# A change to a kernel

A Trainium2 kernel in raw Bass. Each change is traced through the code before it is run; then its result is given, and at the end why.

## The inputs

From the reference program:

~~~python
kernel_name = 'mk_xattn_seq_d4_seqx_r8_5eef44'
~~~

The reference program's inputs, by name, type and shape:

~~~text
x: float32 [4, 256, 256]
ctx_1024: float32 [4, 1601, 128]
pos_1xS: int32 [1, 256]
mask_BxS2_bk0: bool [4, 1601]
mask_BxS_ik0: int32 [4, 256]
L0_xattn_ln_q_g: float32 [256]
L0_xattn_ln_q_b: float32 [256]
L0_xattn_Wq: float32 [256, 1024]
L0_xattn_Wkv: float32 [128, 2048]
L0_xattn_Wo: float32 [1024, 256]
L0_xattn_attn_gate: float32 [1]
L0_xattn_ln_ff_g: float32 [256]
L0_xattn_ln_ff_b: float32 [256]
L0_xattn_W1: float32 [256, 1024]
L0_xattn_W2: float32 [1024, 256]
L0_xattn_ff_gate: float32 [1]
L1_xattn_W_mem: float32 [256, 128]
L1_xattn_W_gate: float32 [256, 512]
L1_xattn_b_gate: float32 [256]
L1_xattn_norm_w: float32 [256]
L2_xattn_ln_in_w: float32 [256]
L2_xattn_ln_post_attn_w: float32 [256]
L2_xattn_ln_post_cross_w: float32 [256]
L2_xattn_v_qkv: float32 [256, 768]
L2_xattn_l_qkv: float32 [256, 768]
L2_xattn_v_dense: float32 [256, 256]
L2_xattn_l_dense: float32 [256, 256]
L2_xattn_cq_w: float32 [256, 128]
L2_xattn_ckv_w: float32 [128, 256]
L2_xattn_cdense_w: float32 [128, 256]
L2_xattn_v_gate: float32 [256, 688]
L2_xattn_v_up: float32 [256, 688]
L2_xattn_v_down: float32 [688, 256]
L2_xattn_l_gate: float32 [256, 688]
L2_xattn_l_up: float32 [256, 688]
L2_xattn_l_down: float32 [688, 256]
L3_xattn_W_mem: float32 [256, 128]
L3_xattn_W_gate: float32 [256, 512]
L3_xattn_b_gate: float32 [256]
L3_xattn_norm_w: float32 [256]
~~~

## The kernel

This version passes the check below. Parts that the changes do not touch are left out, as marked.

~~~python
from contextlib import ExitStack
import numpy as np
import concourse.bass as bass
from concourse import mybir
F32 = mybir.dt.float32
F32R = mybir.dt.float32r
I32 = mybir.dt.int32
U8 = mybir.dt.uint8
ACT = mybir.ActivationFunctionType
ALU = mybir.AluOpType
AX = mybir.AxisListType
P = 128
B, NT, D = 4, 256, 256
TT = NT // P
DC = D // P
S2, M = 1601, 128
KT = -(-S2 // P)
SK = KT * P
HALF, QUART = SK // 2, SK // 4
LAST = S2 - (KT - 1) * P
H0, HD0 = 16, 64
PAIRS = H0 // 2
DUOS = PAIRS // 2
VT = -(-KT // 2)
VS = 4
FF = 1024
H2, HD2, HC2 = 16, 16, 8
FI, FIP = 688, 768
NEG = -1e30
# ... lines 30 to 36 stand in the diff
R_CROSS = R_SELF + 16
N_R = R_CROSS + 16
C_ID, C_ONES, C_SELS, C_SELC, C_COS, C_SIN = 0, 1, 2, 3, 4, 6
N_C, N_CR = 8, 4
# ... lines 41 to 102 left out
        self.handle, self.per, self.primed = handle, per, int(primed)
    def at(self, turn, n=None):
        n = self.per if n is None else n
        assert n > 0 or self.primed
        return turn * self.per + (n + self.primed)
def program(nc, io):
    with ExitStack() as ctx:
        top = [nc.sbuf_base]
        def place(name, shape, dt, where):
            size = int(np.prod(shape[1:])) * (1 if dt == U8 else 4)
            off = -(-where[0] // 64) * 64
            where[0] = off + size
            return nc.alloc_sbuf_tensor_at(name, shape, dt, offset=off)
# ... lines 116 to 119 left out
        def sig(name, per=1, primed=False):
            return Signal(ctx.enter_context(nc.semaphore(name)), per, primed)
        cr = sb("const_r", [P, N_R, P], F32R)
        cc = sb("const_f", [P, N_CR, P])
# ... lines 124 to 132 left out
        cosT, sinT = sb("cos_t", [P, NT]), sb("sin_t", [P, NT])
# ... lines 134 to 139 left out
        prob = sb("probs", [P, 4, 512])
        x0 = sb("x_in", [P, TT, D])
        xa, xb, xn = sb("x_a", [P, TT, D]), sb("x_b", [P, TT, D]), sb("x_normed", [P, TT, D])
# ... lines 143 to 153 left out
        base = top[0]
# ... lines 155 to 160 left out
        assert a[0] == base + 26624
        side(1, "v", [P, KT, 2 * P], F32)
        a[0] = base + MEMORY_END
# ... lines 164 to 167 left out
        maskb = place("mask_ints", [P, SK], I32, [a[0]])
        mrow = place("mask_row", [P, SK], F32, [a[0] + 4 * SK])
# ... lines 170 to 175 stand in the diff
        wraw = place("w_pair", [P, 3, P], F32, a)
        whi = [place(f"w_pair_hi{s}", [P, 3, P], F32R, a) for s in range(2)]
        wlo = [place(f"w_pair_lo{s}", [P, 3, P], F32R, a) for s in range(2)]
        wvraw = place("w_duo", [P, 2 * P], F32, a)
# ... lines 180 to 190 stand in the diff
        w2 = place("w_ff2", [P, FF // P, D], F32, f)
        gt = place("gelu_t", [P, FF // P, NT], F32, f)
# ... lines 193 to 199 left out
        assert f[0] <= base + MEMORY_END
# ... lines 201 to 203 left out
        cx = place("ctx_heads_t", [P, 4, NT], F32, c)
# ... lines 205 to 227 left out
        hv, hl = place("h_v", [P, 6, NT], F32, g), place("h_l", [P, 6, NT], F32, g)
# ... lines 229 to 232 left out
        wcd = place("w_cd", [P, 4, D], F32, w)
# ... lines 234 to 240 left out
        X = [psum("x0", 1024), psum("x1", 1024)]
        ST = [psum("st0", 512), psum("st1", 512)]
        PV = psum("pv", 512)
        MI = psum("mi", 512)
        weights_in, first_in = sig("weights_in"), sig("first_in", 48)
        const_in, const_r, const_t = sig("const_in"), sig("const_r", 3), sig("const_trig_ready", 3)
        batch_in, rows_in, w_ff_in, w_l2_in, w_mlp_in = (sig(n, p) for n, p in (
            ("batch_in", 4 * 16), ("ctx_rows_in", 16), ("w_ff_in", 32), ("w_l2_in", 5 * 16), ("w_mlp_in", 32)))
        out_stored = sig("out_stored", 16, primed=True)
# ... lines 250 to 256 stand in the diff
        x_in, xt_mm, xt_read = sig("x_in", 6), sig("xt_mm", 6), sig("xt_read", 6)
        x0_in, x0t_mm, x0t_read = sig("x0_normed"), sig("x0_t_mm"), sig("x0_t_read")
        w_in, w_split, wv_in, wv_split = sig("w_in", 16), sig("w_split", 2), sig("wv_in", 16), sig("wv_split", 2)
        q_mm, q_hi, q_lo, q_dup = sig("q_mm"), sig("q_hi", 2, primed=True), sig("q_lo", primed=True), sig("q_dup")
        k_mm, k_hi, k_lo, k_one = sig("k_mm", 2), sig("k_hi", 4), sig("k_lo", 2), sig("k_one", 2)
        v_mm, v_read = sig("v_mm", VT), sig("v_read", VT)
        max_mm, max_read = sig("max_mm", 8), sig("max_read", 8, primed=True)
        nmax, nmax_t, shift_set = sig("nmax"), sig("nmax_t"), sig("shift_set")
        st_mm, p_exp, pv_mm = sig("st_mm", KT), sig("p_exp", KT, primed=True), sig("pv_mm", KT, primed=True)
        add_pool = sig("add_pool", KT - 1, primed=True)
        pv_out, sum_mm, recip, norm = sig("pv_out", primed=True), sig("sum_mm", primed=True), sig("recip", primed=True), sig("norm")
        wo_mm, ff1_mm, gelu, ff2_mm = sig("wo_mm"), sig("ff1_mm", 2), sig("gelu", 2), sig("ff2_mm")
# ... lines 269 to 273 left out
        qk_mm, qk_read, v2_mm, v2_read = sig("qk_mm", 2), sig("qk_read", 2, primed=True), sig("v2_mm"), sig("v2_read")
        self_init = sig("self_init", 8)
        kq_mm, kq_read, blk_mm, ms_read = sig("kq_mm"), sig("kq_read", primed=True), sig("blk_mm"), sig("ms_read", primed=True)
        nms_t, ss_set, ss_mm, ps_exp, pvs_mm = sig("nms_t"), sig("ss_set", primed=True), sig("ss_mm", 2), sig("ps_exp", 2, primed=True), sig("pvs_mm", primed=True)
        cn_read, cn_sum = sig("cn_read", primed=True), sig("cn_sum", 2)
        cxm_ready, dense_mm = sig("cxm_ready", 2), sig("dense_mm")
        ck_mm, kn_read, kn_low, cv_mm, cv_read = sig("ck_mm", 4), sig("kn_read", 4), sig("kn_low", 4), sig("cv_mm", 4), sig("cv_read", 4)
        vx_init, qb_init, cq_mm, cq_read = sig("vx_init", 6), sig("qb_init", 3), sig("cq_mm"), sig("cq_read")
# ... lines 282 to 288 stand in the diff
            for s in signals:
                assert s.primed
# ... lines 291 to 294 left out
            return bass.ds(i, n)
# ... lines 296 to 301 stand in the diff
            return max(1, kt)
# ... lines 303 to 308 left out
        def slot(n):
            return prob[:, n % 8] if n % 8 < 4 else prob2[:, n % 8 - 4]
        block = ctx.enter_context(nc.Block())
        @block.sync
        def _(sp):
            n = [0]
            def const(dst, src):
                sp.dma_start(dst, src).then_inc(const_in.handle, 16)
                n[0] += 16
            def load_early(b):
                sp.dma_start(maskb[:], io["mask"][ds(b)].rearrange("o s -> (o s)").partition_broadcast(P)).then_inc(batch_in.handle, 16)
                sp.dma_start(x0[:], io["x"][ds(b)].rearrange("o p t d -> (o p) t d")).then_inc(batch_in.handle, 16)
                sp.dma_start(tokens[:], io["tokens"][ds(b)].rearrange("o p k t -> (o p) k t")).then_inc(batch_in.handle, 16)
                sp.dma_start(tids[:], io["types"][ds(b)].rearrange("o s -> (o s)").partition_broadcast(P)).then_inc(batch_in.handle, 16)
            def load_ctx(b):
                sp.dma_start(craw[:], io["ctxT"][ds(b)].rearrange("o p s -> (o p) s")).then_inc(ctx_in.handle, 16)
            def load_rows(b):
                sp.dma_start(ctxn[:], io["ctxn"][ds(b)].rearrange("o p k m -> (o p) k m")).then_inc(rows_in.handle, 16)
            def load_pair(p):
                sp.dma_start(wraw[:], io["w0"][ds(p)].rearrange("o p k n -> (o p) k n")).then_inc(w_in.handle, 16)
            def load_duo(d):
                sp.dma_start(wvraw[:], io["w0v"][ds(d)].rearrange("o p n -> (o p) n")).then_inc(wv_in.handle, 16)
            def load_next(b, p):
                sp.wait_ge(w_split.handle, w_split.at(b * PAIRS + p - 1))
                load_pair(p)
                if p in (1, 2, 4):
                    d = p // 2 + 1
                    sp.wait_ge(wv_split.handle, wv_split.at(b * DUOS + d - 1))
                    load_duo(d)
            def first(dst, src):
                sp.dma_start(dst, src).then_inc(first_in.handle, 16)
            load_early(0)
            first(cc[:], io["const_f"][:, 0:N_CR])
            first(ck[:], io["const_k"])
            first(feat[:], io["feat"])
# ... lines 344 to 355 stand in the diff
            def body(b, more):
# ... lines 357 to 359 left out
                sp.dma_start(w1[:], io["w1"]).then_inc(w_ff_in.handle, 16)
                sp.dma_start(w2[:], io["w2"]).then_inc(w_ff_in.handle, 16)
                sp.wait_ge(norm.handle, norm.at(b * PAIRS + PAIRS - 1))
                sp.wait_ge(wo_mm.handle, wo_mm.at(b))
                for dst, name in ((wcq, "wcq"), (wcd, "wcd"), (wqk, "wqk"), (wv, "wv2"), (wd, "wd")):
                    sp.dma_start(dst[:], io[name]).then_inc(w_l2_in.handle, 16)
                sp.wait_ge(dense_mm.handle, dense_mm.at(b))
                sp.dma_start(wgu[:], io["wgu"]).then_inc(w_mlp_in.handle, 16)
                sp.dma_start(wdn[:], io["wdn"]).then_inc(w_mlp_in.handle, 16)
                if more:
                    sp.wait_ge(cd_mm.handle, cd_mm.at(b))
# ... lines 371 to 379 left out
                sp.dma_start(io["out"][ds(b)].rearrange("o p t d -> (o p) t d"), xb[:]).then_inc(out_stored.handle, 16)
# ... lines 381 to 384 left out
        def _(pool):
            prime(pool, add_pool)
            def queries(i, s):
                t = par[s]
                pool.wait_ge(q_hi.handle, q_hi.at(i))
                pool.tensor_scalar(t["qst"][0:64], r32(t["qx"][0:64]), 1.0, 0.0, ALU.mult, ALU.add)
                pool.tensor_scalar(t["qst"][64:128], r32(t["qx"][0:64]), 1.0, 0.0, ALU.mult, ALU.add)\
                    .then_inc(q_dup.handle, 1)
                pool.wait_ge(q_dup.handle, q_dup.at(i))
            def keys(i, s, j):
                t = par[s]
                pool.wait_ge(k_hi.handle, k_hi.at(i, 2 * j + 2))
                c = slice(j * HALF, (j + 1) * HALF)
                pool.tensor_scalar(t["kh1"][0:64, :, c], r32(t["kst"][0:64, :, c]), 1.0, 0.0, ALU.mult, ALU.add)\
                    .then_inc(k_one.handle, 1)
                pool.wait_ge(k_one.handle, k_one.at(i, j + 1))
            def fill_keys(s):
                for h in range(2):
                    pool.tensor_scalar(par[s]["kh1"][64:128, h, :], mrow[64:128, :], 1.0,
                                       ck[64:128, K_OH_A + h:K_OH_A + h + 1], ALU.mult, ALU.add)
            def fill_queries(s):
                for h in range(2):
                    for q in ("q2", "qx"):
                        m = pool.tensor_scalar(par[s][q][64:128, h, :], mrow[64:128, 0:NT], 0.0,
                                               ck[64:128, K_ROW96:K_ROW96 + 1], ALU.mult, ALU.add)
                return m
            def prologue(b, first):
                pool.wait_ge(var0_ready.handle, var0_ready.at(b))
                pool.tensor_tensor(rs[:, 2], rs[:, 0], rs[:, 1], ALU.pow).then_inc(rstd0_ready.handle, 1)
# ... lines 414 to 432 stand in the diff
                    pool.wait_ge(var_ready.handle, var_ready.at(b, n))
                    pool.tensor_tensor(rs[:, 2], rs[:, 0], rs[:, 1], ALU.pow).then_inc(rstd_ready.handle, 1)
                    pool.wait_ge(rstd_ready.handle, rstd_ready.at(b, n))
                def pair(p):
                    i = b * PAIRS + p
                    for n, kt in enumerate(range(1, KT)):
                        pool.wait_ge(p_exp.handle, p_exp.at(i, kt + 1))
                        if n == 0:
                            pool.wait_ge(sum_mm.handle, sum_mm.at(i, 0))
                            pool.tensor_tensor(acc[:, 0], prob[:, 0], prob[:, 1], ALU.add).then_inc(add_pool.handle, 1)
                            if p < PAIRS - 1:
                                pool.wait_ge(add_pool.handle, add_pool.at(i, 1))
                                queries(i + 1, 1 - p % 2)
                                keys(i + 1, 1 - p % 2, 0)
                        else:
                            pool.wait_ge(add_pool.handle, add_pool.at(i, n))
                            pool.tensor_tensor(acc[:, 0], acc[:, 0], prob[:, kt % 4], ALU.add).then_inc(add_pool.handle, 1)
                        if kt == 3 and p < PAIRS - 1:
                            pool.wait_ge(add_pool.handle, add_pool.at(i, n + 1))
                            keys(i + 1, 1 - p % 2, 1)
# ... lines 453 to 459 stand in the diff
                for gr in range(4):
                    pool.tensor_scalar(ks2[gr][:, S2:SK], cc[:, C_ONES, 0:SK - S2], 0.0, ck[:, K_PAD_CROSS:K_PAD_CROSS + 1], ALU.mult, ALU.add)\
# ... lines 462 to 469 left out
                pool.wait_ge(x_in.handle, x_in.at(b, 3))
# ... lines 471 to 487 left out
        def _(act):
            prime(act, sc_set, cc_read, out_stored, kq_read, q_hi, qg_read, p_exp, pv_out, p1_exp, ps_exp, pc_exp)
            for dst, name in ((wo, "wo"), (wm, "wm"), (wmT, "wmT"), (wg, "wg")):
                act.dma_start(dst[:], io[name]).then_inc(weights_in.handle, 16)
            def queries(i, s):
                act.wait_ge(q_mm.handle, q_mm.at(i))
                for h in range(2):
                    act.activation(par[s]["qx"][0:64, h], MI[64 * h:64 * h + 64, 0:NT], ACT.Copy).then_inc(q_hi.handle, 1)
            def keys(i, s, j):
                act.wait_ge(k_mm.handle, k_mm.at(i, j + 1))
                for h in range(2):
                    act.activation(
                        par[s]["kst"][0:64, h, j * HALF:(j + 1) * HALF].rearrange("p (c n) -> p c n", c=2),
                        X[j][64 * h:64 * h + 64, :].rearrange("p (c n) -> p c n", c=2)[:, :, 0:QUART],
                        ACT.Copy).then_inc(k_hi.handle, 1)
            def values(b, d, c, bank):
                k0, k1 = 2 * c, min(2 * c + 2, KT)
                act.wait_ge(v_mm.handle, v_mm.at(b * DUOS + d, c + 1))
                act.activation(par[d % 2]["v"][:, k0:k1].rearrange("p k n -> p (k n)"), bank[:, 0:(k1 - k0) * 2 * P], ACT.Copy)\
                    .then_inc(v_read.handle, 1)
            def context(b):
                act.wait_ge(ctx_in.handle, ctx_in.at(b))
                for j in range(2):
                    c = slice(j * HALF, (j + 1) * HALF)
# ... lines 512 to 524 stand in the diff
            def body(b, more):
                def pair(p):
                    i = b * PAIRS + p
                    def probs(kt):
# ... lines 529 to 535 left out
                        act.activation(prob[:, kt % 4], ST[kt % 2][:], ACT.Exp, scale=HD0 ** -0.5).then_inc(p_exp.handle, 1)
                    for k0 in range(0, KT, 2):
                        for kt in range(k0, min(k0 + 2, KT)):
                            probs(kt)
                        if p < PAIRS - 1 and k0 == 0:
                            queries(i + 1, 1 - p % 2)
                            keys(i + 1, 1 - p % 2, 0)
# ... lines 543 to 549 stand in the diff
                            act.wait_ge(w_in.handle, w_in.at(i + 2))
                            act.activation(whi[p % 2][:], wraw[:], ACT.Copy).then_inc(w_split.handle, 1)
                    act.wait_ge(pv_mm.handle, pv_mm.at(i))
                    act.activation(attn[:, p], PV[:, 0:NT], ACT.Copy).then_inc(pv_out.handle, 1)
# ... lines 554 to 564 left out
                def memory_layer(l):
# ... lines 566 to 590 left out
                    act.activation(mct[:].rearrange("p c n -> p (c n)"), (X[0][:, 0:512], PV[:])[l], ACT.Copy).then_inc(mct_ready.handle, 1)
# ... lines 592 to 603 left out
                def cross_v(j):
                    act.wait_ge(cv_mm.handle, cv_mm.at(b, j + 1))
                    k0, k1 = 4 * j, min(4 * j + 4, KT)
# ... lines 607 to 648 left out
                def cross_queries(gr):
                    act.wait_ge(qg_mm.handle, qg_mm.at(b * 4 + gr))
                    for h in range(4):
                        r = slice(32 * h, 32 * h + 32)
                        m = act.activation(qb2[gr % 3][r, h], MI[r, 0:NT], ACT.Identity, bias=ck[r, K_Q_CROSS:K_Q_CROSS + 1])
                    m.then_inc(qg_read.handle, 1)
# ... lines 655 to 659 left out
                def cross_out(gr):
                    act.wait_ge(pvc_mm.handle, pvc_mm.at(b, 2 * KT * (gr + 1)))
                    act.activation(cx[:, gr], PV[:, 0:NT], ACT.Copy).then_inc(cc_read.handle, 1)
# ... lines 663 to 678 left out
                for m in range(6):
                    i = b * 6 + m
                    act.wait_ge(gu_mm.handle, gu_mm.at(i))
                    if m >= 2:
                        act.wait_ge(hid.handle, hid.at(i - 2))
# ... lines 684 to 688 left out
        def _(pe):
            prime(pe, down_mm, sum_mm, pv_mm, pvs_mm, pvc_mm)
            def mm(out, lhsT, rhs, start=True, stop=True):
                return pe.matmul(out, lhsT, rhs, start=start, stop=stop, skip_group_check=True)
            ident, ones = cc[:, C_ID], cc[:, C_ONES]
            pe.wait_ge(first_in.handle, first_in.at(0))
            def x0_transposed(b):
                pe.wait_ge(x0_in.handle, x0_in.at(b))
                for ch in range(DC):
                    for t in range(TT):
                        o = ch * NT + t * P
                        last = pe.transpose(ST[0][:, o:o + P], xn[:, t, ch * P:(ch + 1) * P], ident)
# ... lines 701 to 706 stand in the diff
                for ch in range(DC):
                    for w, x in ((whi, xnh), (whi, xnl), (wlo, xnh)):
                        last = mm(MI[:, 0:NT], w[s][:, ch], x[:, ch], n == 0, n == 5)
                        n += 1
                last.then_inc(q_mm.handle, 1)
            def prep_k(i, s, j, b=None):
                if b is not None:
                    pe.wait_ge(cth_ready.handle, cth_ready.at(b, j + 1))
                for n, (w, x) in enumerate(((whi, cth), (wlo, cth), (whi, ctl))):
                    if b is not None and n == 2:
                        pe.wait_ge(ctl_ready.handle, ctl_ready.at(b, j + 1))
                    for ch in range(2):
                        o = j * HALF + ch * QUART
                        last = mm(X[j][:, ch * 512:ch * 512 + QUART], w[s][:, 2], x[:, o:o + QUART], n == 0, n == 2)
                last.then_inc(k_mm.handle, 1)
            def prep_v(c, bank):
                for kt in range(2 * c, min(2 * c + 2, KT)):
                    o = (kt % 2) * 2 * P
                    for n, (w, x) in enumerate(((wvhi, cth), (wvlo, cth), (wvhi, ctl))):
                        last = mm(bank[:, o:o + 2 * P], x[:, kt * P:(kt + 1) * P], w[:], n == 0, n == 2)
                last.then_inc(v_mm.handle, 1)
            def max_part(i, s, n):
# ... lines 729 to 739 left out
                for ch in range(2):
                    o = half * HALF + ch * QUART
                    last = mm(X[n % 2][:, ch * 512:ch * 512 + QUART], t["qx"][:, h, qt * P:(qt + 1) * P],
                              t["kh1"][:, h, o:o + QUART])
                last.then_inc(max_mm.handle, 1)
# ... lines 745 to 749 left out
            def first_values(b, c):
                if c == 0:
                    pe.wait_ge(wv_split.handle, wv_split.at(b * DUOS))
                if c >= 2:
                    pe.wait_ge(v_read.handle, v_read.at(b * DUOS, c - 1))
                prep_v(c, ST[c % 2])
            def first_max(b, n):
                if n == 0:
                    pe.wait_ge(krows_ready.handle, krows_ready.at(b))
                max_part(b * PAIRS, 0, n)
            def first_shifts(b):
                pe.wait_ge(q_lo.handle, q_lo.at(b * PAIRS))
# ... lines 762 to 784 stand in the diff
                    for n in range(WARM.get(k, 0)):
                        mm(ST[0][:], cr[:, R_ID], cr[:, R_SELF:R_SELF + 4].rearrange("p k n -> p (k n)"))
                    pe.wait_ge(x_in.handle, x_in.at(b, k))
                    for ch in range(DC):
                        for t in range(TT):
                            o = ch * NT + t * P
                            last = pe.transpose(X[0][:, o:o + P], src[:, t, ch * P:(ch + 1) * P], ident)
                    last.then_inc(xt_mm.handle, 1)
                def sums(i):
                    pe.wait_ge(pv_out.handle, pv_out.at(i))
                    pe.wait_ge(add_pool.handle, add_pool.at(i))
                    for h in range(2):
                        m = mm(PV[64 * h:64 * h + 64, NT:2 * NT], ones[:, 0:64], acc[:, 0, h * NT:(h + 1) * NT])
                    m.then_inc(sum_mm.handle, 1)
                def pair(p):
# ... lines 800 to 809 left out
                    def pv(kt):
                        pe.wait_ge(p_exp.handle, p_exp.at(i, kt + 1))
                        if kt == 0:
                            pe.wait_ge(pv_out.handle, pv_out.at(i, 0))
                            pe.wait_ge(recip.handle, recip.at(i, 0))
                            pe.wait_ge(v_read.handle, v_read.at(b * DUOS + p // 2))
# ... lines 816 to 824 left out
                    for k0 in range(0, KT, 2):
                        for kt in range(k0, min(k0 + 2, KT)):
                            scores(kt)
                        if k0 == 0 and p:
                            sums(i - 1)
                        if p < PAIRS - 1:
                            if k0 == 0:
                                prep_q(i + 1, 1 - s)
                                prep_k(i + 1, 1 - s, 0)
                            if k0 == 2:
# ... lines 835 to 841 stand in the diff
                                else:
                                    pe.wait_ge(v_read.handle, v_read.at(b * DUOS + d, c))
                                prep_v(c, MI)
                            if 4 <= k0 < 12:
                                max_part(i + 1, 1 - s, k0 - 4)
                                max_part(i + 1, 1 - s, k0 - 3)
                        if k0:
# ... lines 849 to 864 stand in the diff
                    if last:
                        pe.wait_ge(norm.handle, norm.at(b * PAIRS + PAIRS - 1))
# ... lines 867 to 872 stand in the diff
                pe.wait_ge(w_ff_in.handle, w_ff_in.at(b))
# ... lines 874 to 1036 left out
                def build(j):
# ... lines 1038 to 1043 left out
                    mm(MI[:, NT:2 * NT], cr[:, r + 3], qkl[m2][:, 0], False, True).then_inc(kq_mm.handle, 1)
# ... lines 1045 to 1069 left out
                for j in range(8):
# ... lines 1071 to 1096 left out
                    if j == 6:
                        pe.wait_ge(kq_read.handle, kq_read.at(b * 8 + 7))
                        pe.wait_ge(cn_read.handle, cn_read.at(b * 4 + 1))
                        mm(MI[:, 0:512], cc[:, C_SELS], cx[:, 0:2].rearrange("p k n -> p (k n)")).then_inc(cn_sum.handle, 1)
# ... lines 1101 to 1103 left out
                mm(MI[:, 0:512], cc[:, C_SELS], cx[:, 2:4].rearrange("p k n -> p (k n)")).then_inc(cn_sum.handle, 1)
# ... lines 1105 to 1117 left out
                def cross_queries(gr):
                    r = R_CROSS + 4 * gr
                    pe.wait_ge(qg_read.handle, qg_read.at(b * 4 + gr, 0))
                    if gr >= 2:
                        pe.wait_ge(sc_set.handle, sc_set.at(b * 4 + gr - 2))
                    mm(MI[:, 0:NT], cr[:, r + 2], cqh[:], True, False)
                    mm(MI[:, 0:NT], cr[:, r + 3], cql[:], False, True).then_inc(qg_mm.handle, 1)
# ... lines 1125 to 1145 left out
                def cross_pv(gr, kt):
                    for u in range(2):
                        n = 2 * KT * gr + 2 * kt + u
                        pe.wait_ge(pc_exp.handle, pc_exp.at(b, n + 1))
                        if kt == 0 and u == 0:
                            pe.wait_ge(cc_read.handle, cc_read.at(b * 4 + gr, 0))
                        for h in range(2):
                            hd = 2 * u + h
                            m = mm(PV[32 * hd:32 * hd + 32, 0:NT], vx[:, kt, VXW * (4 * gr + hd):VXW * (4 * gr + hd) + 32],
# ... lines 1155 to 1162 stand in the diff
                for gr in range(4):
                    pe.wait_ge(sc_set.handle, sc_set.at(b * 4 + gr))
                    for k0 in range(0, KT, 2):
                        if k0 == 12 and gr < 3:
                            cross_shifts(gr + 1)
                        for kt in range(k0, min(k0 + 2, KT)):
# ... lines 1169 to 1179 left out
                        if gr == 3 and k0 == 4:
                            pe.wait_ge(cc_read.handle, cc_read.at(b * 4 + 2))
                            mm(X[0][:, 0:512], cc[:, C_SELC], cx[:, 0:2].rearrange("p k n -> p (k n)"))
                            mm(X[0][:, 512:512 + NT], cc[:, C_SELC], cx[:, 2]).then_inc(cc_sum.handle, 1)
                        if k0:
                            cross_pv(gr, k0 - 2)
                            cross_pv(gr, k0 - 1)
                        elif gr:
                            cross_pv(gr - 1, KT - 1)
# ... lines 1189 to 1198 stand in the diff
                pe.wait_ge(w_mlp_in.handle, w_mlp_in.at(b))
                for k in range(6):
                    i = b * 6 + k
                    if k >= 2:
                        pe.wait_ge(hid.handle, hid.at(i - 2))
                    for gu in range(2):
                        n = 0
                        for e2, x in enumerate((xv, xl)):
                            for ch in range(DC):
# ... lines 1208 to 1218 stand in the diff
                        x0_transposed(b + 1)
                m.then_inc(down_mm.handle, 1)
                memory_layer(1, xa, 6)
# ... lines 1222 to 1224 left out
        def _(dve):
# ... lines 1226 to 1228 left out
            def link(ins):
                ins.then_inc(chain.handle, 1)
                count[0] += 1
                dve.wait_ge(chain.handle, turn[0] * chain.per + count[0])
            def ts(out, x, s1, s2, op0=ALU.mult, op1=ALU.add):
                return dve.tensor_scalar(out, x, s1, s2, op0, op1)
            def tt(out, x, y, op):
                return dve.tensor_tensor(out, x, y, op)
            C = sig("const_chain", 100)
            k = [0]
            def clink(ins):
                ins.then_inc(C.handle, 1)
                k[0] += 1
# ... lines 1242 to 1248 stand in the diff
                clink(tt(posf[:], posf[:], vmb[:], ALU.add))
                clink(ts(posf[:], posf[:], 0.0, float(NT - 1), ALU.max, ALU.min))
                for ch in range(2):
                    m = ts(onehot[:, ch], posf[:], ck[:, K_POS0 + ch:K_POS0 + ch + 1], None, ALU.is_equal, ALU.bypass)
                m.then_inc(const_t.handle, 1)
                clink(dve.tensor_copy(wckh[:], wck[:]))
                tt(wckl[:], wck[:], r32(wckh[:]), ALU.subtract)
# ... lines 1256 to 1263 stand in the diff
                ins.then_inc(pro_chain.handle, 1)
                pcount[0] += 1
# ... lines 1266 to 1270 left out
            def split_low(b, p):
                s, i = p % 2, b * PAIRS + p
                dve.wait_ge(w_split.handle, w_split.at(i, 1))
                tt(wlo[s][:], wraw[:], r32(whi[s][:]), ALU.subtract).then_inc(w_split.handle, 1)
            def split_v(b, d):
# ... lines 1276 to 1279 left out
                tt(wvlo[:], wvraw[:], r32(wvhi[:]), ALU.subtract).then_inc(wv_split.handle, 1)
            def queries(i, s):
                t = par[s]
                dve.wait_ge(q_hi.handle, q_hi.at(i))
                for h in range(2):
                    m = tt(t["q2"][0:64, h], MI[64 * h:64 * h + 64, 0:NT], r32(t["qx"][0:64, h]), ALU.subtract)
                m.then_inc(q_lo.handle, 1)
            def keys(i, s, j):
                t = par[s]
                dve.wait_ge(k_hi.handle, k_hi.at(i, 2 * j + 2))
                for h in range(2):
                    c = slice(j * HALF, (j + 1) * HALF)
                    m = tt(t["kst"][64:128, h, c].rearrange("p (c n) -> p c n", c=2),
                           X[j][64 * h:64 * h + 64, :].rearrange("p (c n) -> p c n", c=2)[:, :, 0:QUART],
                           r32(t["kst"][0:64, h, c]).rearrange("p (c n) -> p c n", c=2), ALU.subtract)
                m.then_inc(k_lo.handle, 1)
# ... lines 1296 to 1313 left out
            def mask_row(b):
                plink(ts(mrow[64:128, :], maskb[64:128, :], -1.0, valid[64:128, 1:2], ALU.add, ALU.mult))
                dve.memset(mrow[96:97, S2:SK], NEG).then_inc(batch_ready.handle, 1)
            def x0_normed(b):
# ... lines 1318 to 1320 left out
                for t in range(TT):
# ... lines 1322 to 1329 stand in the diff
                m.then_inc(x0_in.handle, 1)
            def x0_scaled(b):
# ... lines 1332 to 1336 left out
                tt(xnl[:], xnt[:], r32(xnh[:]), ALU.subtract).then_inc(x0t_read.handle, 1)
            def token_types(b):
# ... lines 1339 to 1343 left out
                tt(vmb[:, 0:NT - 1], rec[:, 0:NT - 1], rec[:, 1:NT], ALU.mult).then_inc(types_read.handle, 1)
            def context(b, j):
                c = slice(j * HALF, (j + 1) * HALF)
                dve.wait_ge(cth_ready.handle, cth_ready.at(b, j + 1))
                tt(ctl[:, c], craw[:, c], r32(cth[:, c]), ALU.subtract).then_inc(ctl_ready.handle, 1)
            dve.wait_ge(first_in.handle, first_in.at(0))
            clink(dve.memset(rs[:, 1], -0.5))
# ... lines 1351 to 1363 stand in the diff
            queries(0, 0)
            keys(0, 0, 0)
            keys(0, 0, 1)
# ... lines 1367 to 1372 stand in the diff
            def body(b, ahead):
                turn[0], count[0] = b, 0
                def normed(x, rms, k, n):
# ... lines 1376 to 1381 left out
                    m.then_inc(x_in.handle, 1)
                def rstd(x, rms, n):
# ... lines 1384 to 1393 left out
                    ts(rs[:, 0], mv[:, :, 1], EPS[n], None, ALU.add, ALU.bypass).then_inc(var_ready.handle, 1)
                    dve.wait_ge(rstd_ready.handle, rstd_ready.at(b, n))
                def normalise(p):
# ... lines 1397 to 1400 left out
                    dve.reciprocal(rec[:], PV[:, NT:2 * NT]).then_inc(recip.handle, 1)
                    dve.wait_ge(recip.handle, recip.at(i))
                    dve.wait_ge(pv_out.handle, pv_out.at(i))
                    tt(attn[:, p], attn[:, p], rec[:], ALU.mult).then_inc(norm.handle, 1)
                def pair(p):
# ... lines 1406 to 1426 left out
                    if p in (1, 3):
                        d = p // 2 + 1
                        dve.wait_ge(v_mm.handle, v_mm.at(b * DUOS + d))
# ... lines 1430 to 1433 left out
                dve.wait_ge(wo_mm.handle, wo_mm.at(b))
# ... lines 1435 to 1443 left out
                dve.scalar_tensor_tensor(xa[:].rearrange("p t d -> p (t d)"), PV[:], tgate[:, 1:2],
                                         xb[:].rearrange("p t d -> p (t d)"), ALU.mult, ALU.add).then_inc(x_in.handle, 1)
                def memory_layer(l, k):
# ... lines 1447 to 1451 left out
                    tt(q1l[:], MI[:, 0:NT], r32(q1h[:]), ALU.subtract).then_inc(q1_lo.handle, 1)
# ... lines 1453 to 1484 left out
                    tt(pct[:], PV[:, 0:NT], rec[:], ALU.mult).then_inc(pc_ready.handle, 1)
# ... lines 1486 to 1512 left out
                    if nxt is not None:
                        dve.wait_ge(v_mm.handle, v_mm.at(nxt * DUOS))
# ... lines 1515 to 1528 left out
                for m2 in range(2):
# ... lines 1530 to 1532 left out
                    tab = [w[:].rearrange("p (o n) -> p o n", o=1).to_broadcast([P, 2, NT]) for w in (cosT, sinT)]
# ... lines 1534 to 1537 left out
                    tt(qkl[m2][:], qn[:], r32(qkh[m2][:]), ALU.subtract).then_inc(qk_read.handle, 1)
# ... lines 1539 to 1549 left out
                for j in range(8):
# ... lines 1551 to 1559 left out
                    if j and j % 2 == 0:
                        dve.wait_ge(pvs_mm.handle, pvs_mm.at(i - 1))
                        dve.tensor_copy(cx[:, j // 2 - 1], PV[:, (j // 2 - 1) % 2 * NT:((j // 2 - 1) % 2 + 1) * NT]).then_inc(cn_read.handle, 1)
                scratch = acc[:].rearrange("p k n -> p (k n)")
                def over_sums(k0, k1, sums):
                    part, c = scratch[:, k0 * NT:k1 * NT], cx[:, k0:k1].rearrange("p k n -> p (k n)")
                    link(dve.reciprocal(part, sums))
                    return tt(c, c, part, ALU.mult)
                dve.wait_ge(cn_sum.handle, cn_sum.at(b, 1))
                over_sums(0, 2, MI[:]).then_inc(cxm_ready.handle, 1)
                dve.wait_ge(pvs_mm.handle, pvs_mm.at(b * 8 + 7))
                dve.tensor_copy(cx[:, 3], PV[:, NT:2 * NT]).then_inc(cn_read.handle, 1)
                dve.wait_ge(cn_sum.handle, cn_sum.at(b, 2))
                over_sums(2, 4, MI[:]).then_inc(cxm_ready.handle, 1)
# ... lines 1574 to 1584 left out
                tt(cql[:], MI[:, 0:NT], r32(cqh[:]), ALU.subtract).then_inc(cq_read.handle, 1)
# ... lines 1586 to 1598 left out
                    dve.tensor_reduce(nmx[:], mxc[:], AX.X, ALU.max, negate=True).then_inc(nmc.handle, 1)
                    dve.wait_ge(nmc.handle, nmc.at(b * 4 + gr))
# ... lines 1601 to 1611 stand in the diff
                for k in range(6):
                    i = b * 6 + k
                    dve.wait_ge(silu.handle, silu.at(i))
                    link(tt(hh[:, k % 2], sg[:, k % 2], X[k % 2][:, 512:512 + NT], ALU.mult))
                    link(tt(hv[:, k], hh[:, k % 2], vmb[:], ALU.mult))
                    tt(hl[:, k], hh[:, k % 2], hv[:, k], ALU.subtract).then_inc(hid.handle, 1)
# ... lines 1618 to 1629 left out
                tt(xa[:].rearrange("p t d -> p (t d)"), PV[:], xb[:].rearrange("p t d -> p (t d)"), ALU.add).then_inc(x_in.handle, 1)
# ... lines 1631 to 1635 left out
def layouts(v):
# ... lines 1637 to 1649 left out
    after = np.concatenate([o["types"][:, 1:], np.zeros((B, 1), np.int32)], 1)
# ... lines 1651 to 1693 left out
    wcd = np.zeros((P, 4, D), np.float32)
# ... lines 1695 to 1698 left out
def kernel(**inputs):
# ... lines 1700 to 1705 left out
    io = {k[3:]: nc.dram_tensor(k, a.shape, mybir.dt.from_np(a.dtype), kind="ExternalInput").ap() for k, a in arrays.items()}
    io["out"] = nc.dram_tensor("out", (B, P, TT, D), F32, kind="ExternalOutput").ap()
# ... lines 1708 to 1710 left out
~~~

## The check

Each version is built for the chip and then run in the instruction-level simulator with its race detector on. The run must end, and the outputs must be finite and agree with the reference within bounds. A version can fail by a data race, a semaphore race, a deadlock, NaN or inf, wrong values, a read of memory that it has not written, or a refusal by the build. The simulator fills memory that was never written with NaN and refuses most reads of bytes that still belong to an earlier tile. The race detector takes semaphore waits and drains, with what follows from them, as order. Queue order serves between TensorE's matmuls and transposes, except in the row-tile case below; on another engine it does not order a compute instruction's write after an earlier compute instruction's read, whatever the distance. It also counts as data races, when nothing orders them, two engines on one PSUM bank and 32-partition quadrant, reads included; two matmuls from different row tiles of one tiling mode into one bank and quadrant; and two Pool instructions in which different Q7 cores both read or both write the same 16 partitions, the cores being counted from each operand's start partition. A wait on an engine's compute instruction covers its earlier compute instructions. Most reads of SBUF or PSUM bytes last written under another tensor's name are refused, padding included.

## Change 1, to the kernel above

~~~diff
--- before.py
+++ after.py
@@ -30,7 +30,7 @@
 MEMORY_END = 40960
 NAMES = dict(kst="k_hi_lo", kh1="k_hi_rows", v="v0_", qst="q_hi_hi", q2="q_lo_shift", qx="q_hi")
 EPS = (1e-5, 1e-5, 1e-6, 1e-6, 1e-6, 1e-6, 1e-6)
-CONSTS = 6
+CONSTS = 7
 LNQ_G, LNQ_B, LNF_G, LNF_B, W_IN, W_CROSS, W_POST = range(0, 14, 2)
 R_ID, R_TRIQ, R_TRIK, R_SHA, R_SHB = range(5)
 R_SELF = 5
@@ -170,6 +170,7 @@
         side(1, "kst", [P, 2, SK], F32R)
         side(1, "kh1", [P, 2, SK], F32R)
         tids = place("type_ids", [P, NT], I32, [a[0]])
+        craw_const = place("const_r_raw", [P, N_R - 16, P], F32, [a[0] + 1024])
         side(0, "v", [P, KT, 2 * P], F32)
         for name in ("qst", "q2", "qx"):
             side(1, name, [P, 2, NT], F32R)
@@ -180,11 +181,10 @@
         wvhi, wvlo = place("w_duo_hi", [P, 2 * P], F32R, a), place("w_duo_lo", [P, 2 * P], F32R, a)
         craw = place("ctx_t_raw", [P, SK], F32, [a[0]])
         attn = place("attn_t", [P, PAIRS, NT], F32, a)
-        craw_const = place("const_r_raw", [P, N_R, P], F32, [base])
-        posi = place("positions_int", [P, NT], I32, [base + 20480])
-        posf = place("positions", [P, NT], F32, [base + 21504])
-        onehot = place("pos_onehot", [P, 2, NT], F32, [base + 22528])
-        ctrig = place("const_trig", [P, N_C - N_CR, P], F32, [base + 24576])
+        posi = place("positions_int", [P, NT], I32, [base + 27648])
+        posf = place("positions", [P, NT], F32, [base + 28672])
+        onehot = place("pos_onehot", [P, 2, NT], F32, [base + 29696])
+        ctrig = place("const_trig", [P, N_C - N_CR, P], F32, [base + 31744])
         wck = place("w_ckv", [P, 2, P], F32, [base + 26624])
         f = [base]
         w1 = place("w_ff1", [P, DC, FF], F32, f)
@@ -250,7 +250,7 @@
         ctx_in = sig("ctx_in", 16)
         cth_ready, ctl_ready, types_read = sig("ctx_hi_ready", 2), sig("ctx_lo_ready", 2), sig("types_read")
         batch_ready = sig("batch_ready")
-        krows_ready = sig("krows_ready")
+        krows_ready, side_rows = sig("krows_ready"), sig("side_rows")
         chain, pro_chain = sig("dve_chain", 65), sig("dve_prologue_chain", 11)
         var_ready, rstd_ready = sig("var_ready", len(EPS) - 1), sig("rstd_ready", len(EPS) - 1)
         var0_ready, rstd0_ready = sig("var0_ready"), sig("rstd0_ready")
@@ -282,7 +282,7 @@
         ks_mm, ks_read, qg_mm, qg_read = sig("ks_mm", 8), sig("ks_read", 8), sig("qg_mm"), sig("qg_read", primed=True)
         mc2_mm, mc2_read, nmc, nmc_t, sc_set = sig("maxc_mm", 4 * CPARTS), sig("maxc_read", 4 * CPARTS), sig("nmc"), sig("nmc_t"), sig("sc_set", primed=True)
         sc_mm, pc_exp, pvc_mm = sig("sc_mm", 8 * KT), sig("pc_exp", 8 * KT, primed=True), sig("pvc_mm", 8 * KT, primed=True)
-        cc_read, cc_sum, cc_ready, cd_mm = sig("cc_read", primed=True), sig("cc_sum", 2), sig("cc_ready"), sig("cd_mm")
+        cc_read, cc_sum, cc_ready, cd_mm = sig("cc_read", primed=True), sig("cc_sum", 2), sig("cc_ready", 2), sig("cd_mm")
         gu_mm, silu, hid, down_mm = sig("gu_mm"), sig("silu_done"), sig("hid"), sig("down_mm", primed=True)
         done = sig("batch_done", primed=True)
         def prime(eng, *signals):
@@ -296,6 +296,8 @@
         def v_tile(p, k0):
             if p >= PAIRS - 2 or k0 < 2:
                 return None
+            if p == 0:
+                return (1, k0 // 2 - 2) if 4 <= k0 < 4 + 2 * VS else None
             c = k0 // 2 - 1 if p % 2 == 0 else VS + k0 // 2 - 1
             return (p // 2 + 1, c) if c < (VS if p % 2 == 0 else VT) else None
         def summed(kt):
@@ -344,12 +346,13 @@
             load_pair(0)
             load_ctx(0)
             load_duo(0)
-            const(craw_const[:], io["const_r"])
+            const(posi[:], io["pos"].partition_broadcast(P))
             const(ctrig[:], io["const_f"][:, N_CR:N_C])
             const(wck[:], io["wckv"])
+            const(prob[:].rearrange("p k (c n) -> p (k c) n", n=P), io["const_r"][:, 0:16])
+            const(craw_const[:], io["const_r"][:, 16:N_R])
             const(gates[:], io["gates"].partition_broadcast(P))
             const(rows[:], io["rows"].partition_broadcast(P))
-            const(posi[:], io["pos"].partition_broadcast(P))
             assert n[0] == CONSTS * 16
             load_rows(0)
             load_next(0, 1)
@@ -414,19 +417,20 @@
                 pool.wait_ge(rstd0_ready.handle, rstd0_ready.at(b))
                 pool.wait_ge(batch_ready.handle, batch_ready.at(b))
                 if first:
-                    pool.wait_ge(const_t.handle, const_t.at(0))
-                    pool.wait_ge(x0t_read.handle, x0t_read.at(0))
                     fill_keys(0)
-                    fill_keys(1)
+                    fill_queries(0).then_inc(krows_ready.handle, 1)
                 else:
                     fill_keys(1)
                     pool.wait_ge(down_mm.handle, down_mm.at(b, 0))
                     fill_keys(0)
-                fill_queries(0)
-                fill_queries(1).then_inc(krows_ready.handle, 1)
+                    fill_queries(0)
+                    fill_queries(1).then_inc(krows_ready.handle, 1)
                 queries(b * PAIRS, 0)
                 keys(b * PAIRS, 0, 0)
                 keys(b * PAIRS, 0, 1)
+                if first:
+                    fill_keys(1)
+                    fill_queries(1).then_inc(side_rows.handle, 1)
             prologue(0, True)
             def body(b, more):
                 def rsqrt(n):
@@ -453,7 +457,7 @@
                 for p in range(PAIRS):
                     pair(p)
                 rsqrt(1)
-                pool.wait_ge(wo_mm.handle, wo_mm.at(b))
+                pool.wait_ge(x_in.handle, x_in.at(b, 1))
                 for n, (dst, value) in enumerate(((vx[:], 0.0), (vx[:].rearrange("p k (h d) -> p k h d", d=VXW)[:, :, :, HC2:HC2 + 1], 1.0))):
                     pool.memset(dst, value).then_inc(vx_init.handle, 1)
                     pool.wait_ge(vx_init.handle, vx_init.at(b, n + 1))
@@ -512,13 +516,13 @@
                     act.activation(cth[:, c], craw[:, c], ACT.Copy).then_inc(cth_ready.handle, 1)
             def first_values(b, c):
                 values(b, 0, c, ST[c % 2])
+            context(0)
+            queries(0, 0)
+            keys(0, 0, 0)
+            keys(0, 0, 1)
             act.wait_ge(const_in.handle, CONSTS * 16)
             act.activation(tgate[:], gates[:], ACT.Tanh).then_inc(const_r.handle, 1)
-            context(0)
-            queries(0, 0)
-            act.wait_ge(const_t.handle, const_t.at(0))
-            keys(0, 0, 0)
-            keys(0, 0, 1)
+            act.wait_ge(const_t.handle, const_t.at(0, 1))
             act.wait_ge(types_read.handle, types_read.at(0))
             for c in range(VT):
                 first_values(0, c)
@@ -543,7 +547,7 @@
                         if p < PAIRS - 1 and k0 == 2:
                             keys(i + 1, 1 - p % 2, 1)
                         if v_tile(p, k0):
-                            if p == 0 and k0 == 2:
+                            if p == 0 and k0 == 4:
                                 act.wait_ge(done.handle, done.at(b, 0))
                             values(b, *v_tile(p, k0), MI)
                         if p < PAIRS - 2 and k0 == 8:
@@ -701,6 +705,8 @@
                 last.then_inc(x0t_mm.handle, 1)
             def prep_q(i, s, b=None):
                 pe.wait_ge(w_split.handle, w_split.at(i))
+                if i == 1:
+                    pe.wait_ge(side_rows.handle, side_rows.at(0))
                 if b is not None:
                     pe.wait_ge(x0t_read.handle, x0t_read.at(b))
                 n = 0
@@ -762,23 +768,25 @@
                 shifts(b * PAIRS)
                 pe.wait_ge(v_read.handle, v_read.at(b * DUOS))
             x0_transposed(0)
+            for n in range(4):
+                mm(PV[:], ident, cc[:].rearrange("p k n -> p (k n)"))
+            prep_q(0, 0, 0)
+            prep_k(0, 0, 0, 0)
+            prep_k(0, 0, 1, 0)
+            for c in range(2):
+                first_values(0, c)
             pe.wait_ge(const_in.handle, CONSTS * 16)
             pe.wait_ge(const_t.handle, const_t.at(0, 2))
             for k, tab in enumerate((C_COS, C_SIN)):
                 for ch in range(2):
-                    last = mm(X[1][:, k * NT:(k + 1) * NT], ctrig[:, tab - N_CR + ch], onehot[:, ch], ch == 0, ch == 1)
+                    last = mm(PV[:, k * NT:(k + 1) * NT], ctrig[:, tab - N_CR + ch], onehot[:, ch], ch == 0, ch == 1)
             last.then_inc(const_r.handle, 1)
-            for n in range(4):
-                mm(PV[:], ident, cc[:].rearrange("p k n -> p (k n)"))
-            prep_q(0, 0, 0)
-            pe.wait_ge(const_t.handle, const_t.at(0))
-            prep_k(0, 0, 0, 0)
-            prep_k(0, 0, 1, 0)
-            for c in range(VT):
-                first_values(0, c)
             for n in range(8):
                 first_max(0, n)
+                if n < VT - 2:
+                    first_values(0, n + 2)
             first_shifts(0)
+            pe.wait_ge(const_t.handle, const_t.at(0))
             def body(b, more):
                 i0 = b * PAIRS
                 def transposed(k, src):
@@ -835,7 +843,7 @@
                                 prep_k(i + 1, 1 - s, 1)
                             if v_tile(p, k0):
                                 d, c = v_tile(p, k0)
-                                if k0 == 2:
+                                if c in (0, VS):
                                     pe.wait_ge(wv_split.handle, wv_split.at(b * DUOS + d))
                                     pe.wait_ge(q_hi.handle, q_hi.at(i + 1))
                                     pe.wait_ge(q_lo.handle, q_lo.at(i + 1))
@@ -849,16 +857,15 @@
                             pv(k0 - 2)
                             pv(k0 - 1)
                     if p < PAIRS - 1:
-                        if v_tile(p, 2):
-                            d, c = v_tile(p, 2)
-                            pe.wait_ge(v_read.handle, v_read.at(b * DUOS + d, VS if c == 0 else VT))
+                        if v_tile(p, 4):
+                            d, c = v_tile(p, 4)
+                            pe.wait_ge(v_read.handle, v_read.at(b * DUOS + d, VS if c < VS else VT))
                         pe.wait_ge(q_lo.handle, q_lo.at(i + 1))
                         pe.wait_ge(q_hi.handle, q_hi.at(i + 1))
                         shifts(i + 1)
                     pv(KT - 1)
                 for p in range(PAIRS):
                     pair(p)
-                sums(i0 + PAIRS - 1)
                 pe.wait_ge(weights_in.handle, 4 * 16)
                 pe.wait_ge(norm.handle, norm.at(b * PAIRS + PAIRS - 2))
                 for last in range(2):
@@ -867,6 +874,8 @@
                     for t in range(TT):
                         for p in ((PAIRS - 1,) if last else range(PAIRS - 1)):
                             m = mm(X[0][:, t * 512:t * 512 + D], attn[:, p, t * P:(t + 1) * P], wo[:, p], p == 0, p == PAIRS - 1)
+                        if not last and t == 0:
+                            sums(i0 + PAIRS - 1)
                 m.then_inc(wo_mm.handle, 1)
                 transposed(1, xn)
                 pe.wait_ge(xt_read.handle, xt_read.at(b, 1))
@@ -1155,8 +1164,9 @@
                                    slot(n)[:, h * NT:(h + 1) * NT], kt == 0, kt == KT - 1)
                         m.then_inc(pvc_mm.handle, 1)
                 cross_queries(0)
-                cross_queries(1)
                 for g in range(CPARTS + LEAD):
+                    if g == 4:
+                        cross_queries(1)
                     cross_max(g)
                 cross_shifts(0)
                 g = CPARTS + LEAD
@@ -1189,10 +1199,11 @@
                 cross_pv(3, KT - 1)
                 pe.wait_ge(cc_read.handle, cc_read.at(b * 4 + 3))
                 mm(X[1][:, 0:NT], cc[:, C_SELC], cx[:, 3]).then_inc(cc_sum.handle, 1)
-                pe.wait_ge(cc_ready.handle, cc_ready.at(b))
-                for t in range(TT):
-                    for k in range(4):
-                        m = mm(X[0][:, t * D:(t + 1) * D], cx[:, k, t * P:(t + 1) * P], wcd[:, k], k == 0, k == 3)
+                for last in range(2):
+                    pe.wait_ge(cc_ready.handle, cc_ready.at(b, last + 1))
+                    for t in range(TT):
+                        for k in ((3,) if last else range(3)):
+                            m = mm(X[0][:, t * 512:t * 512 + D], cx[:, k, t * P:(t + 1) * P], wcd[:, k], k == 0, k == 3)
                 m.then_inc(cd_mm.handle, 1)
                 transposed(5, xn)
                 pe.wait_ge(xt_read.handle, xt_read.at(b, 5))
@@ -1208,11 +1219,13 @@
                                 m = mm(X[k % 2][:, gu * 512:gu * 512 + NT], wgu[:, e2, ch, gu, k * P:(k + 1) * P], x[:, ch], n == 0, n == 3)
                                 n += 1
                     m.then_inc(gu_mm.handle, 1)
-                pe.wait_ge(hid.handle, hid.at(b * 6 + 5))
+                pe.wait_ge(hid.handle, hid.at(b * 6 + 4))
                 for t in range(TT):
                     n = 0
-                    for e2, x in enumerate((hv, hl)):
-                        for k in range(6):
+                    for k in range(6):
+                        if t == 0 and k == 5:
+                            pe.wait_ge(hid.handle, hid.at(b * 6 + 5))
+                        for e2, x in enumerate((hv, hl)):
                             m = mm(PV[:, t * D:(t + 1) * D], x[:, k, t * P:(t + 1) * P], wdn[:, e2, k], n == 0, n == 11)
                             n += 1
                     if t == 0 and more:
@@ -1242,7 +1255,8 @@
                 dve.wait_ge(C.handle, k[0])
             def const_cast():
                 dve.wait_ge(const_in.handle, CONSTS * 16)
-                dve.tensor_copy(cr[:], craw_const[:]).then_inc(const_t.handle, 1)
+                dve.tensor_copy(cr[:, 0:16].rearrange("p k n -> p (k n)"), prob[:].rearrange("p k n -> p (k n)"))
+                dve.tensor_copy(cr[:, 16:N_R], craw_const[:]).then_inc(const_t.handle, 1)
             def const_trig():
                 clink(dve.tensor_copy(posf[:], posi[:]))
                 clink(dve.tensor_scalar(vmb[:], posf[:], 0.0, float(NT), ALU.is_lt, ALU.mult))
@@ -1256,8 +1270,8 @@
                 ts(qs[:], cc[:, 0:2].rearrange("p k n -> p (k n)"), 0.0, ck[:, K_SHQ:K_SHQ + 1])
             def const_tables():
                 dve.wait_ge(const_r.handle, const_r.at(0, 2))
-                dve.tensor_copy(cosT[:], X[1][:, 0:NT])
-                dve.tensor_copy(sinT[:], X[1][:, NT:2 * NT]).then_inc(const_t.handle, 1)
+                dve.tensor_copy(cosT[:], PV[:, 0:NT])
+                dve.tensor_copy(sinT[:], PV[:, NT:2 * NT]).then_inc(const_t.handle, 1)
             pcount = [0]
             pturn = [0]
             def plink(ins):
@@ -1322,8 +1336,6 @@
                     m = dve.bn_aggr(mv[:, t], bn[:, t])
                 plink(m)
                 ts(rs[:, 0], mv[:, :, 1], EPS[0], None, ALU.add, ALU.bypass).then_inc(var0_ready.handle, 1)
-                if b == 0:
-                    const_cast()
                 dve.wait_ge(rstd0_ready.handle, rstd0_ready.at(b))
                 for t in range(TT):
                     m = dve.tensor_scalar(xn[:, t], x0[:, t], mv[:, t, 0:1], rs[:, 2, t:t + 1], ALU.subtract, ALU.mult)
@@ -1351,13 +1363,13 @@
             mask_sum(0)
             mask_row(0)
             x0_normed(0)
-            const_trig()
             x0_scaled(0)
-            const_tables()
             split(0, 0)
             context(0, 0)
             context(0, 1)
             split_v(0, 0)
+            const_cast()
+            const_trig()
             split(0, 1)
             token_types(0)
             assert pcount[0] == pro_chain.per, pcount[0]
@@ -1367,6 +1379,7 @@
             for n in range(8):
                 max_part(0, n)
             neg_max(0)
+            const_tables()
             shifts(0, 0)
             dve.wait_ge(v_mm.handle, v_mm.at(0))
             split_v(0, 1)
@@ -1601,11 +1614,11 @@
                 for gr in range(4):
                     cross_max(gr)
                 dve.wait_ge(cc_sum.handle, cc_sum.at(b, 1))
-                over_sums(0, 3, X[0][:, 0:3 * NT])
+                over_sums(0, 3, X[0][:, 0:3 * NT]).then_inc(cc_ready.handle, 1)
                 dve.wait_ge(cc_sum.handle, cc_sum.at(b, 2))
                 over_sums(3, 4, X[1][:, 0:NT]).then_inc(cc_ready.handle, 1)
                 dve.wait_ge(cd_mm.handle, cd_mm.at(b))
-                link(tt(xb[:].rearrange("p t d -> p (t d)"), X[0][:, 0:512], xa[:].rearrange("p t d -> p (t d)"), ALU.add))
+                link(tt(xb[:], X[0][:].rearrange("p (t d) -> p t d", t=TT)[:, :, 0:D], xa[:], ALU.add))
                 normed(xb, True, 5, 5)
                 link(scaled(5, W_POST))
                 by_expert(xw[:], xv[:], xl[:], DC).then_inc(xt_read.handle, 1)
~~~

### Trace

1. The hunks, in order.
- `CONSTS` 6→7; `const_in` target becomes 112.
- `craw_const` shrinks by 16 blocks and moves behind `tids`; `posi`, `posf`, `onehot`, `ctrig` move to base+27648…31744.
- New `side_rows`; `cc_ready` per 1→2.
- `v_tile`: pair 0 starts at k0=4.
- SP: seven const DMAs, one into `prob`.
- Pool prologue: first-batch waits on `const_t` and `x0t_read` removed; side-1 fills move after `keys`; `vx` memset waits on `x_in` instead of `wo_mm`.
- ACT: `context`, `queries`, `keys` move before the `const_in` wait; `const_t` wait becomes count 1; `done` wait moves to k0=4.
- PE: `prep_q` waits on `side_rows`; trig matmuls go to PV; `first_values` is interleaved with `first_max`; v waits re-keyed; last `sums` moved; `cross_queries(1)` delayed; cd matmuls split over two banks of X[0]; down matmuls reordered.
- DVE: `const_cast` reads `prob`; `const_cast`, `const_trig`, `const_tables` move later; `cc_ready` gets a second increment; the `xb` add uses a new view.

2. `const_in`. The calls are posi, ctrig, wck, prob, craw_const, gates, rows: 7×16 = 112 = `CONSTS * 16`. All three waiters (ACT, PE, `const_cast`) ask for the full 112. The `prob` view is 4×4 = 16 blocks of 128 columns, matching `const_r[:, 0:16]`. N_R = 5+16+16 = 37, so `craw_const` is 21 blocks, 10752 bytes, matching `[16:N_R]`.

3. Placement. Side-1 `v` starts at base+26624 and takes 13×256×4 = 13312 bytes, ending at 39936. The moved tensors fall inside it: posi 27648, posf 28672, onehot 29696–31744, ctrig 31744–33792; `wck` was already at 26624. Side-1 `v` is first written by ACT `values(b, 1, 0, MI)` in pair 0. Is that after the readers?
- `onehot` and `ctrig` are read by the trig matmuls, which precede the body's `prep_v` on PE; ACT waits on `v_mm`.
- `wck` and `posf` are read in `const_trig`, which precedes DVE `split_v(0, 1)`; PE waits on `wv_split.at(1)` at c=0 before that `prep_v`.

Both are ordered. `craw_const` shares `a[0]` with side-0 `v` after 1024 bytes. ACT's first write there follows `const_t.at(0, 1)`, raised by the last copy in `const_cast`, which also covers the `prob` read before ACT's Exp writes `prob`. `tids` is covered by `types_read`.

4. `const_t` order on DVE is still cast (1), trig (2), tables (3). PE waits for 2 after `first_values(0, 1)`. DVE reaches `const_trig` after `split_v(0, 0)`, needing of ACT only `context`, provided the first-pair `split` needs no later ACT work; `split` is left out. ACT `keys(0,0,*)` needs `prep_k`, issued before PE's wait. ACT `first_values` needs `types_read`, raised before DVE `queries`. PE `first_max(0,0)` needs `krows_ready`, raised by Pool with no wait on PE. No cycle appears in the printed lines.

5. PV in the prologue. The warm matmuls and trig matmuls are both TensorE, full tile. Cos starts at columns 0:256, accumulates, then sin's start clears the bank's bits after cos is complete; the data stays. `const_tables` waits on `const_r.at(0, 2)` = 2: ACT's tanh gives 1 and PE gives 1, so both are needed; any third incrementer is left out. The body's first `pv` write follows the new `pe.wait_ge(const_t… at(0))` = 3. That wait needs DVE past `neg_max(0)`, whose matmuls are already issued.

6. `first_values` interleave. n=0..4 gives c=2..6, so with 0 and 1 all seven (VT=7) run. c=2 waits for `v_read` ≥1 before reusing ST[0]; c=6 waits ≥5, which is c=4's read of ST[0]. `first_shifts` ends on `v_read` = 7.

7. Pool, first prologue. Does `queries(0,0)` read rows a prior Pool instruction writes? It reads `qx[0:64]`, written by ACT; `fill_queries` writes rows 64:128. The removed waits protected the old constants at base+0…26624, which have moved; what `x0t_read` protected in side 0 or side 1 sits in lines left out. The late `fill_keys(1)` follows Pool `queries`/`keys`, which wait on `q_hi`, after `prep_q(0,0,0)`, after `x0t_read`, so that order survives for side 1. `keys(0,0,1)` ends with a `k_one` wait before the fills, separating them from instructions whose operands start at other partitions. `fill_queries(0)` carries `krows_ready`, but Pool itself does not wait on it before `queries`. The fills read `mrow`/`ck` from partition 64 and write from 64; `queries` reads `qx[0:64]`, where the fill of `qx` writes rows 64:128, and writes `qst`; otherwise different tensors. `keys` writes `kh1[0:64]`, different partitions from the fill. The fills' completion also need not be implied by `q_hi`, but no bytes are shared.

8. `mrow` aliasing. `maskb` and `mrow` are placed at `[a[0]]` and `[a[0] + 4*SK]` without advancing, just before line 170's `side(1, "kst", …)`. So side-1 `kst` (2×SK×4 bytes) starts at the same `a[0]` unless lines 168–169 leave it; `mrow` would be the h=1 half of it. Side-1 `kst` is written by ACT `keys(1, 1, 0)` after `k_mm`, and by DVE after `k_hi`. The late fills read `mrow`. The new `if i == 1: pe.wait_ge(side_rows…)` in `prep_q(1)` precedes `prep_k(1,1,0)` on PE, so those writes follow the fills. `side_rows` reaches 1 once and is waited at 1; Pool raises it before its body, needing only prologue work. If the body is traced with a register `b`, the comparison's handling is left out.

9. `v_tile`. p=0: k0=4,6,8,10 give c=0..3. p=1: k0=2,4,6 give c=4,5,6. p=2: k0=2..8 give c=0..3. `c in (0, VS)` hits the first tile each time. At c=1 the wait `v_read.at(d, 1)` covers MI's previous read. End of pair: `v_tile(0,4)` c=0 → VS; `v_tile(1,4)` c=5 → VT; `v_tile(2,4)` c=1 → VS; p=6 None. These equal the earlier targets. ACT uses the same function, and its `done` wait now sits at the first tile, k0=4. ACT `values` at k0=10 follows `probs(10), probs(11)`; PE issues `prep_v` after those scores and before `pv(8)`, so nothing blocks.

10. Last `sums`. It now follows seven wo matmuls into X[0] bank 0, before the `norm` wait for pair 7, which needs it. It writes PV after its own `pv_out` and `add_pool` waits. The earlier wait, `norm` for pair 6, needs `sums(6)`, issued in pair 7. `x_in.at(b, 1)` for the `vx` memset is raised by DVE after its `wo_mm` wait, so it is later than before.

11. `cross_queries(1)` at g=4 keeps its `qg_read` wait; `cross_max` and `CPARTS` are left out, so its banks cannot be traced.

12. cd matmuls. t=0 uses bank 0, t=1 bank 1, so the two open groups do not clear each other's bits. The first write waits for `cc_ready` 1, raised by the multiply after the linked reciprocal read X[0][0:768]. k=3 waits for 2, after `cx[:, 3]` is scaled; meanwhile DVE reads X[1]. The add views 1024 columns as 2×512 and takes 0:256 each, shape [P,2,256], one PSUM input, all written.

13. Down matmuls. `hid` for k=4 covers k≤4; k=5 waits at t=0. n still runs 0..11. They write PV while DVE reads X[1].

14. Weighing. No printed line gives a certain fault. The riskiest new access is the late Pool read of `mrow` against side-1 `kst` writes, closed by the `side_rows` wait in `prep_q`. What remains possible is a race behind the removed `x0t_read` wait or around `cross_queries(1)`, both in omitted lines. The forecast is a pass.

Verdict before the run: it passes the check (chance of passing: 62 in 100).

### Result

The version failed with a data race.

~~~text
RaceCondition: Serialization hazard (Pool instruction with Q7 core 0 reading SBUF partitions 64-79 then Pool instruction with Q7 core 4 reading SBUF partitions 64-79): the earlier instruction is Pool instruction #22 and engine Pool is only synchronized with Pool instructions through #16 when the current instruction issues; two Q7 cores both reading, or both writing, the same 16 SBUF partitions at the same time can corrupt data and hang the Pool engine (seen on trn2 hardware). Make the Pool engine wait for the earlier instruction's completion before it issues the current one.
Earlier instruction:
I-397 :  PL TensorScalarPtr out=[dt.float32r@q_hi1_104_set+33024:[[512, 64], [1, 256]]] in=[dt.float32@mask_row_96_set+106496:[[1664, 64], [1, 256]], 0, dt.float32@const_cols_51_set+648:[[10, 64], [1, 1]]] op0=AluOpType.mult reverse0=False op1=AluOpType.add reverse1=False apply_transpose=False is_tensor_scalar_addr=False is_scalar_tensor_tensor=False is_tensor_tensor_scan=False negate_second_output=False  update:S[side_rows]++1
Current instruction:
I-400 :  PL TensorTensor wait:S[sum_mm]>=1 out=[dt.float32@prob_sums_85_set:[[1024, 128], [1, 512]]] in=[dt.float32@probs_70_set:[[2048, 128], [1, 512]], dt.float32@probs_70_set+512:[[2048, 128], [1, 512]]] op=AluOpType.add  update:S[add_pool]++1
~~~

## Trying a fix

The earlier instruction, #22, is the last fill of `fill_queries(1)`, raising `side_rows`. Its operands start at partition 64, so Q7 core 0 reads 64-79. The current one is the `acc[:, 0]` add of pair 0: its inputs start at partition 0, so core 4 reads 64-79. Pool's last completed wait, on `k_one` in `keys(0, 0, 1)`, covers through #16; the two `fill_keys(1)` and four `fill_queries(1)` instructions are #17 to #22. The change moved these fills behind `keys` and let only PE wait on `side_rows`. PE's later progress does not order them before this add. Pool must wait for `side_rows` between fills and body; placed in the first prologue, the wait runs once. The fills before `queries` need none: operands starting at 0 span 64 rows, and those starting at 64 keep the same cores.

~~~diff
--- before.py
+++ after.py
@@ -432,4 +432,5 @@
                     fill_keys(1)
                     fill_queries(1).then_inc(side_rows.handle, 1)
+                    pool.wait_ge(side_rows.handle, side_rows.at(0))
             prologue(0, True)
             def body(b, more):
~~~

The increment sits on the last of the six fills, and a wait on it covers the earlier five, so the add starts after all of them. Pool waits only on its own issued work, which adds no cycle and leaves the semaphore count at 1. Space is unchanged. The remaining risk is a second fault hidden behind this early stop, such as the delayed `cross_queries(1)` or the removed `x0t_read` wait, both resting partly on omitted lines. Chance of passing: 85 in 100.

The patched version passed the check.

The pass confirms that Pool's own wait on `side_rows` cures the reported overlap, and the check met no second fault; the patched version was not run on a chip. The wait gives up only the overlap of late fills with what follows on Pool. "Pool's last completed wait, on `k_one`" is false: `p_exp` and `sum_mm` are waited on later. No wait between the `k_one` wait and the add orders any Pool instruction after #16.

## Why change 1 failed

The deciding rule comes from the check: two Pool instructions in which different cores both read, or both write, the same 16 partitions conflict, whatever the tensors, unless a wait or an explicit drain orders them. In the kernel before the change the fills came earlier, and the prologue ended in `keys`, whose `pool.wait_ge(k_one…)` covered them.

The Trainium skill's "GPSIMD Engine Reference" confirms that consecutive Pool instructions are no barrier between cores. A chip run: not run.

The trace in hindsight. Step 7 checked what precedes the late fills ("`keys(0,0,1)` ends with a `k_one` wait before the fills"). It never looked at the Pool instruction after them. Step 8 treated `side_rows` only as PE's wait. That wait does order the side-1 `kst` writes after the fills, but it leaves the fills and the add unordered. Step 14's "No printed line gives a certain fault" is false: the fills, the add and Pool's waits between them are all printed.

Step 7 also used an incomplete test for `fill_queries(0)` against `queries`: "different tensors", "no bytes are shared". The deciding rule concerns partitions and cores. That pair drew no report and stands in the patched version, because no bytes are shared and any 16 partitions that both read, or both write, are reached by the same core in both. The risks named in step 14, the removed `x0t_read` wait and `cross_queries(1)`, also stand unchanged in the patched version, which passed. The counts in steps 2, 3, 6 and 9 hold on recount.

To carry over. When a Pool instruction is moved or added, or a wait near it is removed, check the Pool instructions before and after it that no wait separates from it. Different cores, counted from each operand's start partition, must not both read or both write the same 16 partitions, even in different tensors. A semaphore that only another engine waits on does not order the two unless Pool's own waits follow from it.
